# A change to a kernel

A Trainium2 kernel in Tile for eight cores. Each change is traced through the code before it is run; then its result is given, and at the end why.

## The inputs

From the reference program:

~~~python
kernel_name = 'mk_xattn_ffn_d2_seqx_r4_ba8db4'
~~~

The reference program's inputs, by name, type and shape, before any split over the cores:

~~~text
x: bfloat16 [4, 512, 512]
ctx_2048: bfloat16 [4, 512, 512]
mask_Bx1xS2_ff0: bfloat16 [4, 1, 512]
L0_ffn_Wsh_up: bfloat16 [2, 512, 256]
L0_ffn_Wsh_down: bfloat16 [2, 256, 512]
L0_ffn_Wrt_up: bfloat16 [16, 512, 256]
L0_ffn_Wrt_down: bfloat16 [16, 256, 512]
L0_ffn_W_router: bfloat16 [512, 16]
L1_xattn_Wq: bfloat16 [512, 2048]
L1_xattn_Wk: bfloat16 [512, 2048]
L1_xattn_Wv: bfloat16 [512, 2048]
L1_xattn_Wo: bfloat16 [2048, 512]
L1_ffn_W1: bfloat16 [2048, 512]
L1_ffn_W2: bfloat16 [512, 2048]
L1_ffn_W3: bfloat16 [2048, 512]
~~~

## The kernel

This version passes the check below.

~~~python
import functools
import numpy as np
import ml_dtypes
from concourse import bass, mybir
from concourse.libnrt import (
    TRN2_NUM_CORES_PER_NODE,
    PhysicalAddress,
    get_dma_mask_from_physical,
    logical_to_physical_core_id,
)
from concourse.kernels.custom_comms.operand import DstId, remote_transfer
F32 = mybir.dt.float32
I32 = mybir.dt.int32
BF = mybir.dt.bfloat16
AX = mybir.AxisListType
AL = mybir.AluOpType
AF = mybir.ActivationFunctionType
GROUPS = [list(range(8))]
NODE = TRN2_NUM_CORES_PER_NODE
PAIR_SPEC = ("core_a", "core_b")
ALL_SPEC = ("core_a", "core_b", "hbm")
def input_shard_spec():
    return {
        "x": (PAIR_SPEC, "hbm", None),
        "ctx_2048": (PAIR_SPEC, None, None),
        "mask_Bx1xS2_ff0": (PAIR_SPEC, None, None),
        "L1_xattn_Wk": (None, "hbm"),
        "L1_xattn_Wv": (None, "hbm"),
        "L1_ffn_W1": (ALL_SPEC, None),
        "L1_ffn_W2": (ALL_SPEC, None),
        "L1_ffn_W3": (ALL_SPEC, None),
    }
def _hadamard(n):
    h = np.array([[1.0]], dtype=np.float32)
    while h.shape[0] < n:
        h = np.block([[h, h], [h, -h]])
    return h
@functools.cache
def _same_arms():
    return [logical_to_physical_core_id(g, 0, trn_type="TRN2") for g in range(NODE)] == [
        logical_to_physical_core_id(g, 1, trn_type="TRN2") for g in range(NODE)
    ]
def _arm_target(arm, rank):
    lg = arm.logical % NODE
    tgt = lg - lg % 8 + rank
    phys = logical_to_physical_core_id(tgt, arm.node_id_4 & 1, trn_type="TRN2")
    mask = get_dma_mask_from_physical(arm.pa.phys, phys)
    pa = PhysicalAddress.from_phys(phys)
    return DstId(rid=pa.rid, pnc=pa.pnc), [e for e in range(16) if mask >> e & 1]
def kernel(tc, ins, outs):
    nc = tc.nc
    out = outs[0]
    n_arms = NODE if _same_arms() else 4 * NODE
    ident_d = nc.inline_tensor(np.eye(128, dtype=np.float32).astype(ml_dtypes.bfloat16), name="ident_b")
    had_d = nc.inline_tensor(_hadamard(128).astype(ml_dtypes.bfloat16), name="had128")
    sel = np.zeros((16, 16, 128), np.float32)
    for e in range(16):
        sel[e, e, :] = 1.0
    sel_d = nc.inline_tensor(sel.astype(ml_dtypes.bfloat16), name="sel16")
    rt = np.ones((128, 336), np.float32)
    rt[:, 0:128] = np.triu(np.ones((128, 128)), 1)
    rt[:, 256:320] = np.arange(1, 65)
    rt[:, 320:336] = np.arange(16)
    rt_d = nc.inline_tensor(rt.astype(ml_dtypes.bfloat16), name="route")
    from contextlib import ExitStack
    with ExitStack() as st:
        C = st.enter_context(tc.sbuf_pool(name="const", bufs=1))
        wk2 = st.enter_context(tc.sbuf_pool(name="work", bufs=2))
        wk4 = st.enter_context(tc.sbuf_pool(name="work4", bufs=4))
        OV = st.enter_context(tc.sbuf_pool(name="ov", bufs=1))
        turns = {}
        def ov(name, shape, dtype, off):
            return OV.tile(shape, dtype, name=name, tag="%s_%d" % (name, off), offset=off)
        def rot(name, shape, dtype, off, n, size):
            k = turns.get(name, 0)
            turns[name] = k + 1
            return OV.tile(shape, dtype, name=name, tag="%s_%d" % (name, k), offset=off + (k % n) * size)
        KB = 1024
        pmm = st.enter_context(tc.psum_pool(name="pmm", bufs=4))
        ptr = st.enter_context(tc.psum_pool(name="ptr", bufs=2))
        pac = st.enter_context(tc.psum_pool(name="pac", bufs=2))
        ET = mybir.EngineType
        st.enter_context(tc.manual_schedule(engines={ET.PE, ET.Pool, ET.SP}))
        early = ExitStack()
        early.enter_context(tc.manual_schedule(engines={ET.PE, ET.Pool, ET.SP, ET.Activation, ET.DVE}))
        x_bf = ov("x_bf", [128, 2, 512], BF, 90 * KB)
        nc.sync.dma_start(out=x_bf[:], in_=ins["x"][0].rearrange("(t p) f -> p t f", p=128))
        identb = C.tile([128, 128], BF, name="identb")
        nc.scalar.dma_start(out=identb[:], in_=ident_d[:])
        ctx = ov("ctx", [128, 4, 512], BF, 48 * KB)
        ctx_src = ins["ctx_2048"][0].rearrange("(t p) f -> p t f", p=128)
        nc.sync.dma_start(out=ctx[:, 0:2], in_=ctx_src[:, 0:2])
        nc.sync.dma_start(out=ctx[:, 2:4], in_=ctx_src[:, 2:4])
        wk_src = ins["L1_xattn_Wk"][:].rearrange("(c p) f -> p c f", p=128)
        wv_src = ins["L1_xattn_Wv"][:].rearrange("(c p) f -> p c f", p=128)
        Wk = [C.tile([128, 4, 512], BF, name="Wk%d" % i, tag="wkv%d" % i) for i in range(2)]
        Wv = [C.tile([128, 4, 512], BF, name="Wv%d" % i, tag="wkv%d" % (2 + i)) for i in range(2)]
        nc.sync.dma_start(out=Wk[0][:, :, 0:256], in_=wk_src[:, :, 0:256])
        nc.sync.dma_start(out=Wk[0][:, :, 256:512], in_=wk_src[:, :, 256:512])
        nc.sync.dma_start(out=Wk[1][:], in_=wk_src[:, :, 512:1024])
        bias_b = ov("bias_b", [128, 512], BF, 114 * KB)
        nc.sync.dma_start(out=bias_b[:], in_=ins["mask_Bx1xS2_ff0"][0, 0].partition_broadcast(128))
        nc.sync.dma_start(out=Wv[0][:], in_=wv_src[:, :, 0:512])
        nc.sync.dma_start(out=Wv[1][:], in_=wv_src[:, :, 512:1024])
        pid = nc.sync.partition_id()
        hb = nc.sync.snap(pid % 2)
        warm = C.tile([128, 512], BF, name="warm")
        nc.vector.memset(warm[:], 0.0)
        nhalf = C.tile([128, 1], F32, name="nhalf")
        nc.gpsimd.memset(nhalf[:], -0.5)
        ones2 = C.tile([2, 128], F32, name="ones2")
        nc.gpsimd.memset(ones2[:], 1.0)
        amall = C.tile([2, 8, 1], F32, name="amall")
        Kown = C.tile([128, 8, 512], BF, name="Kown")
        Vown = C.tile([128, 4, 1024], BF, name="Vown")
        Kpeer = C.tile([128, 8, 512], BF, name="Kpeer")
        Vpeer = C.tile([128, 4, 1024], BF, name="Vpeer")
        ccA = tc.collective(replica_groups=GROUPS, shared_outs=[amall[:], Kpeer[:], Vpeer[:]], sems=2)
        cc = ccA.__enter__()
        def ln_a(xt):
            s6 = wk4.tile([128, 6], F32, name="s6")
            nc.vector.bn_stats(out=s6[:], in_=xt)
            mv = wk4.tile([128, 2], F32, name="mv")
            nc.vector.bn_aggr(out=mv[:], in_=s6[:])
            rs = wk4.tile([128, 1], F32, name="rs")
            ve = wk4.tile([128, 1], F32, name="ve")
            nc.vector.tensor_scalar(out=ve[:], in0=mv[:, 1:2], scalar1=1e-5, scalar2=None, op0=AL.add)
            nc.gpsimd.tensor_tensor(out=rs[:], in0=ve[:], in1=nhalf[:], op=AL.pow)
            return mv, rs
        def normed(xt, mr, dst):
            nc.vector.tensor_scalar(
                out=dst, in0=xt, scalar1=mr[0][:, 0:1], scalar2=mr[1][:], op0=AL.subtract, op1=AL.mult
            )
        def ln_pre(xt):
            mr = ln_a(xt)
            xn = wk2.tile([128, 512], BF, name="xn")
            normed(xt, mr, xn[:])
            return xn
        def transpose4(src, dst):
            pt = ptr.tile([128, 4, 128], BF, name="pt")
            for c in range(4):
                nc.tensor.transpose(pt[:, c, :], src[:, c * 128 : (c + 1) * 128], identb[:])
            nc.vector.tensor_copy(out=dst, in_=pt[:])
        def ln_post(xn, nm):
            xT = C.tile([128, 4, 128], BF, name="xT" + nm)
            transpose4(xn, xT[:])
            return xT
        pw_ = pac.tile([128, 512], F32, name="acc")
        for i in range(9):
            nc.tensor.matmul(pw_[:], lhsT=warm[:, 0:128], rhs=warm[:], start=True, stop=True)
        identf = C.tile([128, 128], F32, name="identf")
        nc.vector.tensor_copy(out=identf[:], in_=identb[:])
        y = ov("y", [128, 2, 512], F32, 60 * KB)
        am = C.tile([128, 2], F32, name="am")
        s6 = [wk4.tile([128, 6], F32, name="s6") for _ in range(2)]
        st_ = [
            (wk4.tile([128, 2], F32, name="mv"), wk4.tile([128, 1], F32, name="rs")) for _ in range(2)
        ]
        ve = [wk4.tile([128, 1], F32, name="ve") for _ in range(2)]
        for t in range(2):
            nc.vector.bn_stats(out=s6[t][:], in_=x_bf[:, t, :])
        for t in range(2):
            nc.vector.bn_aggr(out=st_[t][0][:], in_=s6[t][:])
        for t in range(2):
            nc.vector.tensor_scalar(out=ve[t][:], in0=st_[t][0][:, 1:2], scalar1=1e-5, scalar2=None, op0=AL.add)
            nc.gpsimd.tensor_tensor(out=st_[t][1][:], in0=ve[t][:], in1=nhalf[:], op=AL.pow)
        nc.vector.tensor_reduce(
            out=am[:, 1:2], in_=ctx[:], axis=AX.XY, op=AL.max, apply_absolute_value=True
        )
        for t in range(2):
            normed(x_bf[:, t, :], st_[t], y[:, t, :])
        nc.vector.tensor_reduce(out=am[:, 0:1], in_=y[:], axis=AX.XY, op=AL.max, apply_absolute_value=True)
        ctxT = ov("ctxT", [128, 4, 512], BF, 68 * KB)
        for k2 in range(2):
            for c2 in range(2):
                pt = (pmm if k2 else ptr).tile([128, 2, 2, 128], BF, name="mm" if k2 else "pt")
                for c in range(2):
                    for k in range(2):
                        cc_ = 2 * c2 + c
                        nc.tensor.transpose(
                            pt[:, c, k, :], ctx[:, 2 * k2 + k, cc_ * 128 : (cc_ + 1) * 128], identb[:]
                        )
                nc.scalar.copy(
                    ctxT[:, 2 * c2 : 2 * c2 + 2, k2 * 256 : (k2 + 1) * 256], pt[:].rearrange("p c k b -> p c (k b)")
                )
        kps = {}
        def k_head(h, c0=0, c1=4):
            if c0 == 0:
                kps[h] = pmm.tile([128, 512], F32, name="mm")
            p = kps[h]
            for c in range(c0, c1):
                nc.tensor.matmul(
                    p[:], lhsT=Wk[h // 4][:, c, (h % 4) * 128 : (h % 4 + 1) * 128], rhs=ctxT[:, c, :],
                    start=c == 0, stop=c == 3,
                )
            if c1 == 4:
                nc.scalar.copy(Kown[:, h, :], p[:])
        def v_part(i):
            hf, kt = i // 4, i % 4
            p = pmm.tile([128, 512], F32, name="mm")
            for c in range(4):
                nc.tensor.matmul(
                    p[:], lhsT=ctxT[:, c, kt * 128 : (kt + 1) * 128], rhs=Wv[hf][:, c, :],
                    start=c == 0, stop=c == 3,
                )
            nc.scalar.copy(Vown[:, kt, hf * 512 : (hf + 1) * 512], p[:])
        pk = [pmm.tile([128, 512], F32, name="mm") for _ in range(2)]
        for k2 in range(2):
            for h in range(2):
                for c in range(4):
                    nc.tensor.matmul(
                        pk[h][:, k2 * 256 : (k2 + 1) * 256], lhsT=Wk[0][:, c, h * 128 : (h + 1) * 128],
                        rhs=ctxT[:, c, k2 * 256 : (k2 + 1) * 256], start=c == 0, stop=c == 3,
                    )
        for h in range(2):
            nc.scalar.copy(Kown[:, h, :], pk[h][:])
        k_head(2)
        k_head(3, 0, 2)
        pam = pac.tile([2, 128], F32, name="acc")
        nc.tensor.matmul(pam[:], lhsT=am[:], rhs=identf[:], start=True, stop=True)
        amloc = C.tile([2, 1], F32, name="amloc")
        nc.vector.tensor_reduce(out=amloc[:], in_=pam[:], axis=AX.X, op=AL.max)
        inc = cc.remote_dma_broadcast_einops(
            amall[:], amloc[:], remote_sem=cc.sems[0], repeat="R p f -> S p R f"
        )
        gate = ov("gate", [2, 1024], BF, 0)
        nc.gpsimd.tensor_copy(out=gate[:, 0:1], in_=amloc[:])
        cc.wait_inc(cc.sems[0], inc, acquire=[amall[:]])
        xb = ov("xb", [128, 2, 512], F32, 64 * KB)
        for t in range(2):
            nc.gpsimd.tensor_tensor(out=xb[:, t, :], in0=x_bf[:, t, :], in1=bias_b[:], op=AL.add)
        k_head(3, 2, 4)
        gm = C.tile([2, 1], F32, name="gm")
        nc.vector.tensor_reduce(out=gm[:], in_=amall[:].rearrange("p a b -> p (a b)"), axis=AX.X, op=AL.max)
        gd = C.tile([2, 2], F32, name="gd")
        nc.vector.tensor_scalar(out=gd[:], in0=identf[0:2, 0:2], scalar1=gm[:, 0:1], scalar2=None, op0=AL.mult)
        k_head(4)
        pg = pac.tile([128, 2], F32, name="acc")
        nc.tensor.matmul(pg[:], lhsT=ones2[:], rhs=gd[:], start=True, stop=True)
        gb = C.tile([128, 2], F32, name="gb")
        nc.vector.tensor_scalar(out=gb[:], in0=pg[:], scalar1=1e-12, scalar2=None, op0=AL.max)
        rg = C.tile([128, 2], F32, name="rg")
        nc.vector.reciprocal(rg[:], gb[:])
        VK = float(2 ** 20 + 1)
        sv = C.tile([128, 2], F32, name="sv")
        nc.vector.tensor_scalar(out=sv[:], in0=rg[:], scalar1=448.0, scalar2=None, op0=AL.mult)
        inv = C.tile([128, 1], F32, name="inv")
        nc.vector.tensor_scalar(
            out=inv[:], in0=gb[:, 0:1], scalar1=gb[:, 1:2], scalar2=1.0 / (448.0 * 448.0), op0=AL.mult, op1=AL.mult
        )
        def load_up(name, src, off):
            u = ov(name, [128, 4, 256], BF, off * KB)
            nc.sync.dma_start(out=u[:], in_=src.rearrange("(c p) f -> p c f", p=128))
            return u
        def load_down(name, src, off):
            d = ov(name, [128, 2, 512], BF, off * KB)
            nc.sync.dma_start(out=d[:], in_=src.rearrange("(c p) f -> p c f", p=128))
            return d
        su, sd, ru, rd = [], [], [], []
        su.append(load_up("su0", ins["L0_ffn_Wsh_up"][0], 0))
        Wr = C.tile([128, 4, 16], BF, name="Wr")
        nc.sync.dma_start(out=Wr[:], in_=ins["L0_ffn_W_router"][:].rearrange("(c p) f -> p c f", p=128))
        cst = C.tile([128, 336], BF, name="cst")
        nc.sync.dma_start(out=cst[:], in_=rt_d[:])
        W2 = ov("W2", [64, 2048], BF, 56 * KB)
        nc.sync.dma_start(out=W2[:], in_=ins["L1_ffn_W2"][:])
        W13 = ov("W13", [128, 2, 2, 512], BF, 52 * KB)
        nc.sync.dma_start(out=W13[:, 0], in_=ins["L1_ffn_W1"][:].rearrange("(t p) f -> p t f", p=128))
        su.append(load_up("su1", ins["L0_ffn_Wsh_up"][1], 2))
        nc.sync.dma_start(out=W13[:, 1], in_=ins["L1_ffn_W3"][:].rearrange("(t p) f -> p t f", p=128))
        had = C.tile([128, 128], BF, name="had")
        nc.sync.dma_start(out=had[:], in_=had_d[:])
        for i in range(2):
            sd.append(load_down("sd%d" % i, ins["L0_ffn_Wsh_down"][i], 4 + 2 * i))
        for e in range(16):
            ru.append(load_up("ru%d" % e, ins["L0_ffn_Wrt_up"][e], 8 + 2 * e))
        Wq = C.tile([128, 2, 4, 1024], BF, name="Wq")
        wq_src = ins["L1_xattn_Wq"][:].rearrange("(c p) f -> p c f", p=128)
        ctxq = ov("ctxq", [128, 4, 512], BF, 72 * KB)
        xq = ov("xq", [128, 2, 512], BF, 92 * KB)
        M0 = float(1.5 * 2 ** 14)
        def q_scale(src, k):
            z = rot("qz", [128, 512], F32, 98 * KB, 6, 2 * KB)
            nc.scalar.activation(z[:], src, AF.Copy, scale=sv[:, k : k + 1])
            return z
        def q_pool_a(z):
            t1 = rot("qt", [128, 512], F32, 110 * KB, 2, 2 * KB)
            nc.scalar.mul(t1[:], z[:], VK)
            d = rot("qd", [128, 512], F32, 76 * KB, 6, 2 * KB)
            nc.gpsimd.tensor_tensor(out=d[:], in0=t1[:], in1=z[:], op=AL.subtract)
            return t1, d
        def q_pool(z):
            t1, d = q_pool_a(z)
            nc.gpsimd.tensor_tensor(out=d[:], in0=t1[:], in1=d[:], op=AL.subtract)
            return d
        def q_a(z):
            d = rot("qd", [128, 512], F32, 76 * KB, 6, 2 * KB)
            nc.vector.scalar_tensor_tensor(
                out=d[:], in0=z[:], scalar=VK, in1=z[:], op0=AL.mult, op1=AL.subtract
            )
            return d
        def q_b(z, d):
            nc.vector.scalar_tensor_tensor(
                out=d[:], in0=z[:], scalar=VK, in1=d[:], op0=AL.mult, op1=AL.subtract
            )
        def q_c(d, dst):
            nc.vector.tensor_scalar(out=dst, in0=d[:], scalar1=M0, scalar2=M0, op0=AL.add, op1=AL.subtract)
        def q_d(dst):
            nc.vector.tensor_scalar(out=dst, in0=dst, scalar1=448.0, scalar2=-448.0, op0=AL.min, op1=AL.max)
        xqT = ov("xqT", [128, 2, 4, 128], BF, 94 * KB)
        x1 = C.tile([128, 2, 512], F32, name="x1")
        def l0_mm(t):
            p = pac.tile([128, 512], F32, name="acc")
            for n, c in enumerate((0, 3, 2, 1)):
                nc.tensor.matmul(p[:], lhsT=xqT[:, t, c, :], rhs=ctxq[:, c, :], start=n == 0, stop=n == 3)
            return p
        def l0_add(t, p):
            nc.vector.scalar_tensor_tensor(
                out=x1[:, t, :], in0=p[:], scalar=inv[:, 0:1], in1=xb[:, t, :], op0=AL.mult, op1=AL.add
            )
        zx = q_scale(y[:, 0, :], 0)
        dx = q_a(zx)
        z3 = q_scale(ctx[:, 3, :], 1)
        d3 = q_pool(z3)
        q_b(zx, dx)
        z0 = q_scale(ctx[:, 0, :], 1)
        q_c(dx, xq[:, 0, :])
        d0 = q_a(z0)
        q_d(xq[:, 0, :])
        q_b(z0, d0)
        k_head(5)
        z2 = q_scale(ctx[:, 2, :], 1)
        d2 = q_pool(z2)
        z1 = q_scale(ctx[:, 1, :], 1)
        k_head(6)
        q_c(d0, ctxq[:, 0, :])
        q_c(d3, ctxq[:, 3, :])
        d1 = q_a(z1)
        q_d(ctxq[:, 0, :])
        q_d(ctxq[:, 3, :])
        q_b(z1, d1)
        zy = q_scale(y[:, 1, :], 0)
        k_head(7)
        ty, dy = q_pool_a(zy)
        transpose4(xq[:, 0, :], xqT[:, 0])
        v_part(0)
        q_c(d1, ctxq[:, 1, :])
        q_c(d2, ctxq[:, 2, :])
        q_d(ctxq[:, 1, :])
        q_d(ctxq[:, 2, :])
        v_part(1)
        nc.vector.tensor_tensor(out=dy[:], in0=ty[:], in1=dy[:], op=AL.subtract)
        v_part(2)
        v_part(3)
        px = l0_mm(0)
        q_c(dy, xq[:, 1, :])
        q_d(xq[:, 1, :])
        l0_add(0, px)
        v_part(4)
        pt = ptr.tile([128, 4, 128], BF, name="pt")
        for c in range(4):
            nc.tensor.transpose(pt[:, c, :], xq[:, 1, c * 128 : (c + 1) * 128], identb[:])
        nc.scalar.copy(xqT[:, 1], pt[:])
        mr0 = ln_a(x1[:, 0, :])
        v_part(5)
        px = l0_mm(1)
        xn0 = [wk2.tile([128, 512], BF, name="xn"), wk2.tile([128, 512], BF, name="xn")]
        normed(x1[:, 0, :], mr0, xn0[0][:])
        l0_add(1, px)
        v_part(6)
        xT0 = [ln_post(xn0[0], "b0"), None]
        mr1 = ln_a(x1[:, 1, :])
        wsend = ov("wsend", [128, 3, 1024], BF, 84 * KB)
        def w13_T(w):
            pt = pmm.tile([128, 4, 2, 128], BF, name="mm")
            for c in range(4):
                for hh in range(2):
                    nc.tensor.transpose(pt[:, c, hh, :], W13[:, w, hh, c * 128 : (c + 1) * 128], identb[:])
            nc.scalar.copy(wsend[:, w, :], pt[:].rearrange("p a b c -> p (a b c)"))
        w2t = ov("w2t", [128, 1024], BF, 96 * KB)
        def w2_T():
            pt = pmm.tile([128, 16, 64], BF, name="mm")
            for a in range(16):
                nc.tensor.transpose(pt[:, a, :], W2[:, a * 128 : (a + 1) * 128], identb[0:64, 0:64])
            nc.scalar.copy(w2t[:], pt[:].rearrange("p a b -> p (a b)"))
        CAP = 64
        mask, gate_v, lgs, exs, nms, pls = {}, {}, {}, {}, {}, {}
        def router_mm(t):
            pls[t] = ptr.tile([128, 16], F32, name="pt")
            for c in range(4):
                nc.tensor.matmul(pls[t][:], lhsT=xT0[t][:, c, :], rhs=Wr[:, c, :], start=c == 0, stop=c == 3)
        def router_a(t):
            lgs[t] = wk2.tile([128, 16], F32, name="lg")
            nc.vector.tensor_copy(out=lgs[t][:], in_=pls[t][:])
            m8 = wk2.tile([128, 8], F32, name="m8")
            nc.vector.max(out=m8[:], in_=lgs[t][:])
            mask[t] = wk2.tile([128, 16], BF, name="mask")
            nc.vector.tensor_scalar(out=mask[t][:], in0=lgs[t][:], scalar1=m8[:, 1:2], scalar2=None, op0=AL.is_ge)
            nms[t] = wk2.tile([128, 1], F32, name="nm")
            nc.vector.tensor_scalar(out=nms[t][:], in0=m8[:, 0:1], scalar1=-1.0, scalar2=None, op0=AL.mult)
        def router_exp(t):
            exs[t] = (wk2.tile([128, 16], F32, name="ex"), wk2.tile([128, 1], F32, name="sm"))
            nc.scalar.activation(exs[t][0][:], lgs[t][:], AF.Exp, bias=nms[t][:, 0:1], accum_out=exs[t][1][:])
        def router_b(t):
            rsm = wk2.tile([128, 1], F32, name="rsm")
            nc.vector.reciprocal(rsm[:], exs[t][1][:])
            gate_v[t] = wk2.tile([128, 16], BF, name="g2")
            nc.vector.scalar_tensor_tensor(
                out=gate_v[t][:], in0=exs[t][0][:], scalar=rsm[:, 0:1], in1=mask[t][:], op0=AL.mult, op1=AL.mult
            )
        tri, ones_b, slots = cst[:, 0:128], cst[:, 128:256], cst[:, 256:320]
        ppos, posm = {}, {}
        def positions_mm(t):
            p = ptr.tile([128, 2, 16], F32, name="pt")
            ppos[t] = p
            if t == 0:
                nc.tensor.matmul(p[:, 0, :], lhsT=tri, rhs=mask[0][:], start=True, stop=True)
            else:
                nc.tensor.matmul(p[:, 0, :], lhsT=ones_b, rhs=mask[0][:], start=True, stop=False)
                nc.tensor.matmul(p[:, 0, :], lhsT=tri, rhs=mask[1][:], start=False, stop=True)
                nc.tensor.matmul(p[:, 1, :], lhsT=ones_b, rhs=mask[0][:], start=True, stop=False)
                nc.tensor.matmul(p[:, 1, :], lhsT=ones_b, rhs=mask[1][:], start=False, stop=True)
        def positions(t):
            posm[t] = wk2.tile([128, 16], BF, name="posm")
            nc.vector.scalar_tensor_tensor(
                out=posm[t][:], in0=ppos[t][:, 0, :], scalar=1.0, in1=mask[t][:], op0=AL.add, op1=AL.mult
            )
        D = [ov("D%d" % t, [128, 16, 64], BF, (40 + 2 * t) * KB) for t in range(2)]
        Dg = [ov("Dg%d" % t, [128, 16, 64], BF, (44 + 2 * t) * KB) for t in range(2)]
        XT = [ov("XT%d" % h, [128, 4, 512], BF, (98 + 4 * h) * KB) for h in range(2)]
        GT = [ov("GT%d" % t, [128, 8, 128], BF, (106 + 2 * t) * KB) for t in range(2)]
        def one_hot(t, h):
            es = slice(8 * h, 8 * h + 8)
            nc.vector.tensor_tensor(
                out=D[t][:, es, :], in0=slots.unsqueeze(1).to_broadcast([128, 8, 64]),
                in1=posm[t][:, es].unsqueeze(2).to_broadcast([128, 8, 64]), op=AL.is_equal,
            )
        def gated(t):
            nc.gpsimd.tensor_tensor(
                out=Dg[t][:], in0=D[t][:], in1=gate_v[t][:].unsqueeze(2).to_broadcast([128, 16, 64]), op=AL.mult
            )
        pdis = {}
        def dispatch(h, c, t):
            if t == 0:
                pdis[h, c] = pmm.tile([128, 512], F32, name="mm")
            nc.tensor.matmul(
                pdis[h, c][:], lhsT=xn0[t][:, c * 128 : (c + 1) * 128],
                rhs=D[t][:, 8 * h : 8 * h + 8, :].rearrange("p a b -> p (a b)"), start=t == 0, stop=t == 1,
            )
            if t == 1:
                if c % 2 == 1:
                    nc.scalar.copy(XT[h][:, c, :], pdis[h, c][:])
                else:
                    nc.vector.tensor_copy(out=XT[h][:, c, :], in_=pdis[h, c][:])
        def combine_T(t):
            p = ptr.tile([128, 8, 128], BF, name="pt")
            for k in range(8):
                nc.tensor.transpose(
                    p[:, k, :], Dg[t][:, 2 * k : 2 * k + 2, :].rearrange("p a b -> p (a b)"), identb[:]
                )
            nc.vector.tensor_copy(out=GT[t][:], in_=p[:])
        mid = [ov("mid%d" % g, [128, 4, 2, 64], BF, (110 + g) * KB) for g in range(4)]
        def routed_up(g):
            p = pmm.tile([128, 4, 2, 64], F32, name="mm")
            for k in range(4):
                e = 4 * g + k
                for j in range(2):
                    for c in range(4):
                        nc.tensor.matmul(
                            p[:, k, j, :], lhsT=ru[e][:, c, j * 128 : (j + 1) * 128],
                            rhs=XT[e // 8][:, c, (e % 8) * 64 : (e % 8 + 1) * 64], start=c == 0, stop=c == 3,
                        )
            nc.scalar.activation(mid[g][:], p[:], AF.Gelu)
        ysb = {}
        def routed_down(p):
            y_ = pmm.tile([128, 512], F32, name="mm")
            for j in range(2):
                for q in range(2):
                    e = 2 * p + q
                    nc.tensor.matmul(
                        y_[q * 64 : (q + 1) * 64, :], lhsT=mid[e // 4][:, e % 4, j, :], rhs=rd[e][:, j, :],
                        start=j == 0, stop=j == 1,
                    )
            ysb[p] = ov("ysb%d" % p, [128, 512], BF, (24 + p) * KB)
            if p % 2 == 0:
                nc.scalar.copy(ysb[p][:], y_[:])
            else:
                nc.vector.tensor_copy(out=ysb[p][:], in_=y_[:])
        yacc = {}
        def combine(p, t):
            nc.tensor.matmul(yacc[t][:], lhsT=GT[t][:, p, :], rhs=ysb[p][:], start=False, stop=p == 7)
        sups, smid = {}, {}
        def shared_up(i, t):
            if t == 0:
                sups[i] = pac.tile([128, 2, 256], F32, name="acc")
            for j in range(2):
                for c in range(4):
                    nc.tensor.matmul(
                        sups[i][:, j, t * 128 : (t + 1) * 128], lhsT=su[i][:, c, j * 128 : (j + 1) * 128],
                        rhs=xT0[t][:, c, :], start=c == 0, stop=c == 3,
                    )
        def shared_act(i):
            smid[i] = ov("smid%d" % i, [128, 2, 256], BF, (48 + i) * KB)
            nc.scalar.activation(smid[i][:], sups[i][:], AF.Gelu)
        def shared_down(i, t):
            if i == 0:
                yacc[t] = pac.tile([128, 512], F32, name="acc")
            for j in range(2):
                nc.tensor.matmul(
                    yacc[t][:], lhsT=smid[i][:, j, t * 128 : (t + 1) * 128], rhs=sd[i][:, j, :],
                    start=(i == 0 and j == 0), stop=False,
                )
        w2_T()
        router_mm(0)
        v_part(7)
        router_a(0)
        normed(x1[:, 1, :], mr1, xn0[1][:])
        shared_up(0, 0)
        positions_mm(0)
        router_exp(0)
        positions(0)
        w13_T(0)
        xT0[1] = ln_post(xn0[1], "b1")
        shared_up(1, 0)
        router_b(0)
        router_mm(1)
        shared_up(0, 1)
        router_a(1)
        one_hot(0, 0)
        router_exp(1)
        shared_up(1, 1)
        positions_mm(1)
        positions(1)
        one_hot(1, 0)
        one_hot(0, 1)
        gated(0)
        router_b(1)
        one_hot(1, 1)
        gated(1)
        for i in range(2):
            shared_act(i)
        for c in range(4):
            dispatch(0, c, 0)
        for c in range(4):
            dispatch(0, c, 1)
        key = C.tile([1, 16], F32, name="key")
        nc.vector.scalar_tensor_tensor(
            out=key[:], in0=ppos[1][0:1, 1, :], scalar=16.0, in1=cst[0:1, 320:336], op0=AL.mult, op1=AL.add
        )
        top = C.tile([1, 8], F32, name="top")
        nc.vector.max(out=top[:], in_=key[:])
        flagi = C.tile([1, 1], I32, name="flagi")
        nc.vector.tensor_copy(out=flagi[:], in_=top[:, 0:1])
        early.close()
        fw = [ov("fw%d" % i, [128, 16, 64], F32, (76 + 4 * i) * KB) for i in range(2)]
        def fwht_w2():
            for hf in range(2):
                p = ptr.tile([128, 512], F32, name="pt")
                nc.tensor.matmul(p[:], lhsT=had[:], rhs=w2t[:, hf * 512 : (hf + 1) * 512], start=True, stop=True)
                nc.scalar.mul(
                    fw[0][:, hf * 8 : (hf + 1) * 8, :].rearrange("p a b -> p (a b)"), p[:],
                    float(1.0 / np.sqrt(2048.0)),
                )
            cur = 0
            for s in range(4):
                h = 1 << s
                src = fw[cur][:].rearrange("p (g two h) d -> p g two (h d)", two=2, h=h)
                if s < 3:
                    dst = fw[1 - cur][:].rearrange("p (g two h) d -> p g two (h d)", two=2, h=h)
                else:
                    dst = wsend[:, 2, :].rearrange("p (g two hd) -> p g two hd", two=2, hd=h * 64)
                nc.gpsimd.tensor_tensor(out=dst[:, :, 0, :], in0=src[:, :, 0, :], in1=src[:, :, 1, :], op=AL.add)
                nc.gpsimd.tensor_tensor(
                    out=dst[:, :, 1, :], in0=src[:, :, 0, :], in1=src[:, :, 1, :], op=AL.subtract
                )
                cur = 1 - cur
        CUTS = ((0, 4), (4, 8))
        fin = [C.tile([128, 8, 256], BF, name="fin%d" % i, tag="wkv%d" % i)[:] for i in range(4)]
        junk = C.tile([128, 2], F32, name="junk")
        for e in range(8):
            rd.append(load_down("rd%d" % e, ins["L0_ffn_Wrt_down"][e], 60 + 2 * e))
        nc.sync.dma_start(out=Wq[:, 0], in_=wq_src[:, :, bass.ds(hb * 1024, 1024)])
        for i in range(2):
            shared_down(i, 0)
        for c in range(4):
            dispatch(1, c, 0)
            dispatch(1, c, 1)
        fwht_w2()
        routed_up(0)
        routed_up(1)
        for e in range(8, 16):
            rd.append(load_down("rd%d" % e, ins["L0_ffn_Wrt_down"][e], 8 + 2 * (e - 8)))
        nc.sync.dma_start(out=Wq[:, 1], in_=wq_src[:, :, bass.ds((1 - hb) * 1024, 1024)])
        combine_T(0)
        combine_T(1)
        routed_up(2)
        routed_up(3)
        for p in range(8):
            routed_down(p)
        Wo = ov("Wo", [128, 2, 8, 512], BF, 48 * KB)
        wo_src = ins["L1_xattn_Wo"][:]
        for arm in tc.SwitchCoreId([mybir.EngineType.Pool], n=n_arms):
            dst, eng = _arm_target(arm, (arm.logical % 8) ^ 1)
            eng = eng[: len(eng) // 2 * 2]
            half = len(eng) // 2
            kv_inc = 2 * half
            tr = []
            for es, s_, d_ in ((eng[:half], Kown, Kpeer), (eng[half:], Vown, Vpeer)):
                tr.append(
                    remote_transfer(
                        dst_ids=[dst], dma_engine_mask=sum(1 << e for e in es),
                        remote_sem=cc.sems[1].sem,
                        src=s_[:].rearrange("p a b -> p (a b)"), dst=d_[:].rearrange("p a b -> p (a b)"),
                    )
                )
            cc.remote_dma_fused(tr)
        cc.wait_inc(cc.sems[1], kv_inc, acquire=[Kpeer[:], Vpeer[:]])
        ccA.__exit__(None, None, None)
        for p in range(8):
            combine(p, 0)
        for i in range(2):
            shared_down(i, 1)
        for p in range(8):
            combine(p, 1)
        w13_T(1)
        over = nc.values_load(flagi[0:1, 0:1], min_val=0, max_val=256 * 16 + 15)
        with tc.If(over > CAP * 16 + 15, preferred_fallthrough_block=False):
            more = wk2.tile([1, 8], F32, name="more")
            nc.vector.tensor_scalar(out=more[:], in0=top[:], scalar1=CAP * 16 + 15.5, scalar2=None, op0=AL.is_gt)
            nmore = wk2.tile([1, 1], F32, name="nmore")
            nc.vector.tensor_reduce(out=nmore[:], in_=more[:], axis=AX.X, op=AL.add)
            nmi = wk2.tile([1, 1], I32, name="nmi")
            nc.vector.tensor_copy(out=nmi[:], in_=nmore[:])
            ids = wk2.tile([1, 8], I32, name="ids")
            nc.vector.tensor_copy(out=ids[:], in_=top[:])
            nc.vector.tensor_scalar(out=ids[:], in0=ids[:], scalar1=15, scalar2=None, op0=AL.bitwise_and)
            gT = wk2.tile([16, 256], BF, name="gT")
            for t in range(2):
                rg = wk2.tile([128, 16], BF, name="rg")
                nc.vector.scalar_tensor_tensor(
                    out=rg[:], in0=posm[t][:], scalar=CAP + 0.5, in1=gate_v[t][:], op0=AL.is_gt, op1=AL.mult
                )
                pgt = ptr.tile([16, 128], BF, name="pt")
                nc.tensor.transpose(pgt[:], rg[:], identb[:])
                nc.vector.tensor_copy(out=gT[:, t * 128 : (t + 1) * 128], in_=pgt[:])
            n_more = nc.values_load(nmi[0:1, 0:1], min_val=0, max_val=8)
            with tc.For_i(0, n_more, 1) as it:
                e = nc.values_load(ids[0:1, bass.ds(it, 1)], min_val=0, max_val=15)
                u = ov("fu", [128, 4, 256], BF, 32 * KB)
                d = ov("fd", [128, 2, 512], BF, 34 * KB)
                sl = ov("fs", [16, 128], BF, 36 * KB)
                nc.sync.dma_start(
                    out=u[:], in_=ins["L0_ffn_Wrt_up"][bass.ds(e, 1)].rearrange("o (c p) f -> p (o c) f", p=128)
                )
                nc.sync.dma_start(out=sl[:], in_=sel_d[:, bass.ds(e, 1), :].rearrange("k o f -> k (o f)"))
                nc.sync.dma_start(
                    out=d[:], in_=ins["L0_ffn_Wrt_down"][bass.ds(e, 1)].rearrange("o (c p) f -> p (o c) f", p=128)
                )
                pu = pmm.tile([128, 2, 256], F32, name="mm")
                for t in range(2):
                    for j in range(2):
                        for c in range(4):
                            nc.tensor.matmul(
                                pu[:, j, t * 128 : (t + 1) * 128], lhsT=u[:, c, j * 128 : (j + 1) * 128],
                                rhs=xT0[t][:, c, :], start=c == 0, stop=c == 3,
                            )
                pgb = ptr.tile([128, 256], F32, name="pt")
                nc.tensor.matmul(pgb[:], lhsT=sl[:], rhs=gT[:], start=True, stop=True)
                fm = ov("fm", [128, 2, 256], BF, 50 * KB)
                nc.scalar.activation(fm[:], pu[:], AF.Gelu)
                for j in range(2):
                    nc.vector.tensor_tensor(out=fm[:, j, :], in0=fm[:, j, :], in1=pgb[:], op=AL.mult)
                for t in range(2):
                    r = pmm.tile([128, 512], F32, name="mm")
                    for j in range(2):
                        nc.tensor.matmul(
                            r[:], lhsT=fm[:, j, t * 128 : (t + 1) * 128], rhs=d[:, j, :], start=j == 0, stop=j == 1
                        )
                    nc.vector.tensor_tensor(out=x1[:, t, :], in0=r[:], in1=x1[:, t, :], op=AL.add)
        ln1 = ExitStack()
        ln1.enter_context(tc.manual_schedule(engines={ET.PE, ET.Pool, ET.SP, ET.Activation, ET.DVE}))
        nc.scalar.activation(junk[:, 0:1], mid[3][:, 0, 0, 0:1], AF.Exp)
        x2 = C.tile([128, 2, 512], F32, name="x2")
        nc.vector.tensor_tensor(out=x2[:, 0, :], in0=yacc[0][:], in1=x1[:, 0, :], op=AL.add)
        xn1 = [ln_pre(x2[:, 0, :])]
        for s_, off in ((0, hb * 1024), (1, (1 - hb) * 1024)):
            nc.sync.dma_start(
                out=Wo[:, s_], in_=wo_src[bass.ds(off, 1024), :].rearrange("(c p) f -> p c f", p=128)
            )
        xT1 = [C.tile([128, 4, 128], BF, name="xTc0"), None]
        pt = ptr.tile([128, 4, 128], BF, name="pt")
        for c in range(4):
            nc.tensor.transpose(pt[:, c, :], xn1[0][:, c * 128 : (c + 1) * 128], identb[:])
        nc.scalar.copy(xT1[0][:, 0:2], pt[:, 0:2])
        nc.vector.tensor_copy(out=xT1[0][:, 2:4], in_=pt[:, 2:4])
        nc.vector.tensor_tensor(out=x2[:, 1, :], in0=yacc[1][:], in1=x1[:, 1, :], op=AL.add)
        xn1.append(ln_pre(x2[:, 1, :]))
        ln1.close()
        x3 = ov("x3", [128, 2, 512], F32, 88 * KB)
        qT = ov("qT", [128, 2, 16, 128], BF, 64 * KB)
        oT = ov("oT", [128, 2, 16, 128], BF, 72 * KB)
        SC = float(1.0 / np.sqrt(128.0))
        qp = {}
        def q_head(t, h):
            if h % 4 == 0:
                if t == 0 and h % 8 == 4:
                    qp[t] = ptr.tile([128, 4, 128], F32, name="pt")
                else:
                    qp[t] = pmm.tile([128, 4, 128], F32, name="mm")
            p = qp[t]
            for c in range(4):
                nc.tensor.matmul(
                    p[:, h % 4, :], lhsT=Wq[:, h // 8, c, (h % 8) * 128 : (h % 8 + 1) * 128],
                    rhs=xT1[t][:, c, :], start=c == 0, stop=c == 3,
                )
            if h % 4 == 3:
                nc.scalar.mul(qT[:, t, h - 3 : h + 1, :], p[:], SC)
        pns, pTs, pos = {}, {}, {}
        def scores(t, h):
            Kt = (Kown if h < 8 else Kpeer)[:, h % 8, :]
            p = pmm.tile([128, 512], F32, name="mm")
            nc.tensor.matmul(p[:], lhsT=qT[:, t, h, :], rhs=Kt, start=True, stop=True)
            nmx = wk4.tile([128, 1], F32, name="nmx")
            nc.vector.tensor_reduce(out=nmx[:], in_=p[:], axis=AX.X, op=AL.max, negate=True)
            pe = rot("pe", [128, 512], BF, 94 * KB, 4, KB)
            ssum = wk4.tile([128, 1], F32, name="ssum")
            nc.scalar.activation(pe[:], p[:], AF.Exp, bias=nmx[:, 0:1], accum_out=ssum[:])
            rsu = wk4.tile([128, 1], F32, name="rsu")
            nc.vector.reciprocal(rsu[:], ssum[:])
            pn = rot("pn", [128, 512], BF, 98 * KB, 6, KB)
            nc.gpsimd.tensor_scalar(
                out=pn[:], in0=pe[:], scalar1=rsu[:, 0:1], scalar2=1.0, op0=AL.mult, op1=AL.mult
            )
            pns[t, h] = pn
        def probs_T(t, j):
            ptt = ptr.tile([128, 2, 4, 128], BF, name="pt")
            for k in range(2):
                for c in range(4):
                    nc.tensor.transpose(ptt[:, k, c, :], pns[t, 2 * j + k][:, c * 128 : (c + 1) * 128], identb[:])
            pT = rot("pT", [128, 2, 4, 128], BF, 104 * KB, 3, 2 * KB)
            nc.vector.tensor_copy(out=pT[:], in_=ptt[:])
            pTs[t, j] = pT
        def av(t, j):
            if j % 2 == 0:
                pos[t] = pac.tile([128, 4, 128], F32, name="acc")
            po = pos[t]
            for k in range(2):
                h = 2 * j + k
                Vt = Vown if h < 8 else Vpeer
                for c in range(4):
                    nc.tensor.matmul(
                        po[:, h % 4, :], lhsT=Vt[:, c, (h % 8) * 128 : (h % 8 + 1) * 128],
                        rhs=pTs[t, j][:, k, c, :], start=c == 0, stop=c == 3,
                    )
            if j % 2 == 1:
                g = j // 2
                nc.scalar.copy(oT[:, t, g * 4 : (g + 1) * 4, :], po[:])
        pw = {}
        def wo(t, hs):
            for h in hs:
                if h == 0:
                    pw[t] = pmm.tile([128, 512], F32, name="mm")
                nc.tensor.matmul(
                    pw[t][:], lhsT=oT[:, t, h, :], rhs=Wo[:, h // 8, h % 8, :], start=h == 0, stop=h == 15
                )
        def attn_out(t):
            nc.vector.tensor_tensor(out=x3[:, t, :], in0=pw[t][:], in1=x2[:, t, :], op=AL.add)
            return ln_pre(x3[:, t, :])
        steps = [(t, j) for t in range(2) for j in range(8)]
        fill = {i: [] for i in range(16)}
        q1 = list(range(16))
        for i, n in zip(range(2, 12), (2, 2, 2, 2, 2, 2, 1, 1, 1, 1)):
            for _ in range(n):
                fill[i].append(functools.partial(q_head, 1, q1.pop(0)))
        for i, hs in ((12, (0, 4)), (13, (4, 8)), (14, (8, 12)), (15, (12, 16))):
            fill[i].append(functools.partial(wo, 0, range(*hs)))
        xn2 = [None, None]
        def score_pair(i):
            t, j = steps[i]
            scores(t, 2 * j)
            scores(t, 2 * j + 1)
        def q_group(g):
            for h in range(4 * g, 4 * g + 4):
                q_head(0, h)
        q_group(0)
        q_group(1)
        score_pair(0)
        q_group(2)
        score_pair(1)
        xT1[1] = ln_post(xn1[1], "c1")
        q_group(3)
        wall = ov("wall", [128, 8, 3, 1024], BF, 0 * KB)
        ccB = tc.collective(
            replica_groups=GROUPS, shared_outs=[wall[:]] + fin, sems=4
        )
        cc = ccB.__enter__()
        inc = cc.remote_dma_broadcast_einops(
            wall[:].rearrange("p r w f -> p r (w f)"), wsend[:].rearrange("p w f -> p (w f)"),
            remote_sem=cc.sems[0], repeat="R p f -> S p R f",
        )
        cc.wait_inc(cc.sems[0], inc, acquire=[wall[:]])
        for i in range(2, 16 + 2):
            if i < 16:
                score_pair(i)
                for f in fill[i]:
                    f()
                if i == 15:
                    xn2[0] = attn_out(0)
            probs_T(*steps[i - 2])
            if i >= 3:
                av(*steps[i - 3])
        nc.scalar.activation(junk[:, 1:2], pns[1, 15][:, 0:1], AF.Silu)
        wo(1, range(0, 8))
        xT2 = [ln_post(xn2[0], "d0"), None]
        wo(1, range(8, 12))
        av(*steps[15])
        fin_src = ov("fin_src", [128, 2, 512], BF, 92 * KB)
        hid = [ov("hid%d" % t, [128, 16, 128], BF, (80 + 4 * t) * KB) for t in range(2)]
        def ffn_up(t, g):
            pg_ = pmm.tile([128, 4, 128], F32, name="mm")
            pl_ = pmm.tile([128, 4, 128], F32, name="mm")
            for w, p in ((0, pg_), (1, pl_)):
                for k in range(4):
                    hc = g * 4 + k
                    for c in range(4):
                        lo = c * 256 + (hc % 2) * 128
                        nc.tensor.matmul(
                            p[:, k, :], lhsT=wall[:, hc // 2, w, lo : lo + 128], rhs=xT2[t][:, c, :],
                            start=c == 0, stop=c == 3,
                        )
            sg = rot("sg", [128, 4, 128], BF, 110 * KB, 4, KB)
            nc.scalar.activation(sg[:], pg_[:], AF.Silu)
            nc.vector.tensor_tensor(out=hid[t][:, g * 4 : (g + 1) * 4, :], in0=sg[:], in1=pl_[:], op=AL.mult)
        def ffn_down(t, r0, nr, ks, pd):
            for a in ks:
                nc.tensor.matmul(
                    pd[:].rearrange("p (r d) -> p r d", r=nr), lhsT=hid[t][:, a, :],
                    rhs=wall[:, r0 : r0 + nr, 2, a * 64 : (a + 1) * 64], start=a == 0, stop=a == 15,
                )
        dsts = out[:].rearrange("b (s t p) f -> t p (b s) f", t=2, p=128)
        def send(t, lo, n, dst_tiles, sem):
            k = len(dst_tiles)
            w = n // k
            def engines(src, dst_phys):
                m = get_dma_mask_from_physical(src, dst_phys)
                es = [e for e in range(16) if m >> e & 1]
                return es[: min(len(es), 8) // k * k]
            for arm in tc.SwitchCoreId([mybir.EngineType.Pool, mybir.EngineType.SP], n=n_arms):
                r = arm.logical % 8
                lg_ = arm.logical % NODE
                phys = [
                    logical_to_physical_core_id(lg_ - lg_ % 8 + q, arm.node_id_4 & 1, trn_type="TRN2")
                    for q in range(8)
                ]
                if r:
                    pa = PhysicalAddress.from_phys(phys[0])
                    es = engines(arm.pa.phys, phys[0])
                    per = len(es) // k
                    cc.remote_dma_fused(
                        [
                            remote_transfer(
                                dst_ids=[DstId(rid=pa.rid, pnc=pa.pnc)],
                                dma_engine_mask=sum(1 << e for e in es[q * per : (q + 1) * per]),
                                remote_sem=sem.sem, src=fin_src[:, t, lo + q * w : lo + (q + 1) * w],
                                dst=f[:, r, 0:w],
                            )
                            for q, f in enumerate(dst_tiles)
                        ]
                    )
                else:
                    nc.sync.dma_start(
                        out=dsts[t][:, 0, lo : lo + n], in_=fin_src[:, t, lo : lo + n]
                    )
                    total = sum(len(engines(phys[q], phys[0])) for q in range(1, 8))
                    cc.wait_inc(sem, total, acquire=list(dst_tiles))
                    for q, f in enumerate(dst_tiles):
                        nc.sync.dma_start(
                            out=dsts[t][:, 1:8, lo + q * w : lo + (q + 1) * w], in_=f[:, 1:8, 0:w]
                        )
        ffn_up(0, 0)
        wo(1, range(12, 16))
        xn2[1] = attn_out(1)
        ffn_up(0, 1)
        ffn_up(0, 2)
        xT2[1] = ln_post(xn2[1], "d1")
        ffn_up(0, 3)
        ffn_up(1, 0)
        pd = pac.tile([128, 512], F32, name="acc")
        ffn_down(0, 0, 8, range(16), pd)
        nc.vector.tensor_tensor(out=fin_src[:, 0, :], in0=pd[:], in1=x3[:, 0, :], op=AL.add)
        send(0, 0, 512, fin[0:2], cc.sems[1])
        for g in range(1, 4):
            ffn_up(1, g)
        for q, (r0, r1) in enumerate(CUTS):
            pd = pac.tile([128, (r1 - r0) * 64], F32, name="acc")
            ffn_down(1, r0, r1 - r0, range(16), pd)
            sl = slice(r0 * 64, r1 * 64)
            nc.vector.tensor_tensor(out=fin_src[:, 1, sl], in0=pd[:], in1=x3[:, 1, sl], op=AL.add)
            send(1, r0 * 64, (r1 - r0) * 64, fin[2 + q : 3 + q], cc.sems[2 + q])
        ccB.__exit__(None, None, None)
~~~

## The check

Each version is built for the chip and then run in the instruction-level simulator with its race detector on. The run must end, and the outputs must be finite and agree with the reference within bounds. A version can fail by a data race, a semaphore race, a deadlock, NaN or inf, wrong values, a read of memory that it has not written, or a refusal by the build. The simulator fills memory that was never written with NaN and refuses most reads of bytes that still belong to an earlier tile. Tile gives a tile its slot at its first write; tiles of one tag take their slots in the order in which the code first writes them, while other ready work may be reordered; a deadlock over slots is found when the kernel is built.

## Change 1, to the kernel above

~~~diff
--- before.py
+++ after.py
@@ -264,7 +264,7 @@
         nc.sync.dma_start(out=cst[:], in_=rt_d[:])
         W2 = ov("W2", [64, 2048], BF, 56 * KB)
         nc.sync.dma_start(out=W2[:], in_=ins["L1_ffn_W2"][:])
-        W13 = ov("W13", [128, 2, 2, 512], BF, 52 * KB)
+        W13 = C.tile([128, 2, 2, 512], BF, name="W13")
         nc.sync.dma_start(out=W13[:, 0], in_=ins["L1_ffn_W1"][:].rearrange("(t p) f -> p t f", p=128))
         su.append(load_up("su1", ins["L0_ffn_Wsh_up"][1], 2))
         nc.sync.dma_start(out=W13[:, 1], in_=ins["L1_ffn_W3"][:].rearrange("(t p) f -> p t f", p=128))
@@ -342,8 +342,8 @@
         zy = q_scale(y[:, 1, :], 0)
         k_head(7)
         ty, dy = q_pool_a(zy)
+        v_part(0)
         transpose4(xq[:, 0, :], xqT[:, 0])
-        v_part(0)
         q_c(d1, ctxq[:, 1, :])
         q_c(d2, ctxq[:, 2, :])
         q_d(ctxq[:, 1, :])
@@ -622,7 +622,24 @@
             shared_down(i, 1)
         for p in range(8):
             combine(p, 1)
-        w13_T(1)
+        ln1 = ExitStack()
+        ln1.enter_context(tc.manual_schedule(engines={ET.PE, ET.Pool, ET.SP, ET.Activation, ET.DVE}))
+        nc.scalar.activation(junk[:, 0:1], mid[3][:, 0, 0, 0:1], AF.Exp)
+        x2 = C.tile([128, 2, 512], F32, name="x2")
+        xT1 = [C.tile([128, 4, 128], BF, name="xTc0"), None]
+        def first_tile():
+            nc.vector.tensor_tensor(out=x2[:, 0, :], in0=yacc[0][:], in1=x1[:, 0, :], op=AL.add)
+            xn = ln_pre(x2[:, 0, :])
+            pt = ptr.tile([128, 4, 128], BF, name="pt")
+            for c in range(4):
+                nc.tensor.transpose(pt[:, c, :], xn[:, c * 128 : (c + 1) * 128], identb[:])
+            nc.scalar.copy(xT1[0][:, 0:2], pt[:, 0:2])
+            nc.vector.tensor_copy(out=xT1[0][:, 2:4], in_=pt[:, 2:4])
+        first_tile()
+        for s_, off in ((0, hb * 1024), (1, (1 - hb) * 1024)):
+            nc.sync.dma_start(
+                out=Wo[:, s_], in_=wo_src[bass.ds(off, 1024), :].rearrange("(c p) f -> p c f", p=128)
+            )
         over = nc.values_load(flagi[0:1, 0:1], min_val=0, max_val=256 * 16 + 15)
         with tc.If(over > CAP * 16 + 15, preferred_fallthrough_block=False):
             more = wk2.tile([1, 8], F32, name="more")
@@ -666,7 +683,7 @@
                             )
                 pgb = ptr.tile([128, 256], F32, name="pt")
                 nc.tensor.matmul(pgb[:], lhsT=sl[:], rhs=gT[:], start=True, stop=True)
-                fm = ov("fm", [128, 2, 256], BF, 50 * KB)
+                fm = ov("fm", [128, 2, 256], BF, 40 * KB)
                 nc.scalar.activation(fm[:], pu[:], AF.Gelu)
                 for j in range(2):
                     nc.vector.tensor_tensor(out=fm[:, j, :], in0=fm[:, j, :], in1=pgb[:], op=AL.mult)
@@ -677,22 +694,8 @@
                             r[:], lhsT=fm[:, j, t * 128 : (t + 1) * 128], rhs=d[:, j, :], start=j == 0, stop=j == 1
                         )
                     nc.vector.tensor_tensor(out=x1[:, t, :], in0=r[:], in1=x1[:, t, :], op=AL.add)
-        ln1 = ExitStack()
-        ln1.enter_context(tc.manual_schedule(engines={ET.PE, ET.Pool, ET.SP, ET.Activation, ET.DVE}))
-        nc.scalar.activation(junk[:, 0:1], mid[3][:, 0, 0, 0:1], AF.Exp)
-        x2 = C.tile([128, 2, 512], F32, name="x2")
-        nc.vector.tensor_tensor(out=x2[:, 0, :], in0=yacc[0][:], in1=x1[:, 0, :], op=AL.add)
-        xn1 = [ln_pre(x2[:, 0, :])]
-        for s_, off in ((0, hb * 1024), (1, (1 - hb) * 1024)):
-            nc.sync.dma_start(
-                out=Wo[:, s_], in_=wo_src[bass.ds(off, 1024), :].rearrange("(c p) f -> p c f", p=128)
-            )
-        xT1 = [C.tile([128, 4, 128], BF, name="xTc0"), None]
-        pt = ptr.tile([128, 4, 128], BF, name="pt")
-        for c in range(4):
-            nc.tensor.transpose(pt[:, c, :], xn1[0][:, c * 128 : (c + 1) * 128], identb[:])
-        nc.scalar.copy(xT1[0][:, 0:2], pt[:, 0:2])
-        nc.vector.tensor_copy(out=xT1[0][:, 2:4], in_=pt[:, 2:4])
+            first_tile()
+        xn1 = [None]
         nc.vector.tensor_tensor(out=x2[:, 1, :], in0=yacc[1][:], in1=x1[:, 1, :], op=AL.add)
         xn1.append(ln_pre(x2[:, 1, :]))
         ln1.close()
@@ -783,6 +786,7 @@
             for h in range(4 * g, 4 * g + 4):
                 q_head(0, h)
         q_group(0)
+        w13_T(1)
         q_group(1)
         score_pair(0)
         q_group(2)
~~~

### Trace

1. Hunks in order.
 (a) `W13` moves from `ov(...)` at 52 KB to pool `C`, 2·2·512·2 = 4096 bytes per partition.
 (b) `v_part(0)` goes before `transpose4(xq[:, 0, :], xqT[:, 0])`; tags "mm" and "pt".
 (c) `w13_T(1)` leaves its place after `combine(p, 1)`. There `ln1` opens, with the `junk` Exp, `x2`, `xT1`, `first_tile()` and the two `Wo` loads, all now ahead of the `tc.If`.
 (d) `fm` moves from 50 KB to 40 KB.
 (e) After the `For_i`, inside the If, `first_tile()` is called again. The old block is removed and `xn1 = [None]`.
 (f) `w13_T(1)` runs between `q_group(0)` and `q_group(1)`.

2. Does `C` still fit with 4096 more bytes? In bytes, slots padded to 32:
 - `identb` 256, wkv tags 16384 (the `fin` tiles share them), `warm` 1024, `nhalf`/`ones2`/`amall` 576.
 - K and V, own and peer, 32768; six xT tiles 6144; `identf` 512; eight small scalars 256.
 - `Wr`, `cst`, `had` 1056; `Wq` 16384; `x1` 4096; `key`, `top`, `flagi`, `junk` 160; `x2` 4096; `W13` 4096.
 The sum is 87808. `OV` reaches furthest with `bias_b`, 114 KB + 1 KB = 117760. "work" has xn 2048, router tiles 704 and overflow tiles 1344, total 4096. "work4" has seven tags of 4·32, total 896. Altogether 210560. The Trainium skill's SBUF page gives about 208 KiB usable after the descriptor scratch, 212992. About 2432 bytes remain. Any scratch a collective takes is not printed; on the printed lines it fits.

3. Hunk (b). Could the swap jam slots? "mm" has four buffers. `v_part(0)` follows `k_head(4)` to `k_head(7)`, so it takes `k_head(4)`'s slot, freed by that head's `nc.scalar.copy(Kown...)`. That copy precedes the `zy` and `ty` work on ACT. ACT order does not change, because `transpose4` evacuates on DVE. On DVE, the copy into `xqT[:, 0]` still stands after `q_b(z1, d1)` and before `q_c(d1, ...)`. The PE now does 16 matmuls before the transposes, and those matmuls need only `ctxT` and `Wv[0]`. No instruction in that chain needs `xqT`, so there is no cycle.

4. Hunk (c), `Wo` loads. `Wo` covers 48–64 KB. Earlier holders:
 - `ctx` 48–52, consumed by quantisation;
 - `smid` 48–50, last read by `shared_down(i, 1)`, printed before the loads;
 - `W2` 56–60, read by `w2_T`;
 - `y` 60–64, and `rd0`, `rd1` at 60–64, read by `routed_down(0)`.
 Was `W13` at 52–56 a live holder, since `w13_T(1)` now reads it after the load? It would have been; hunk (a) takes it out of that range. All remaining readers precede the DMA in code, so the tracked releases can be waited on without a cycle.

5. Does anything inside the If still write into 48–64 KB? The old `fm` at 50 KB would have overwritten loaded `Wo`. It now takes 40–41 KB. That range was `D[0]` (40–42), whose readers are `gated(0)` and the `dispatch` calls, all earlier. `fu` 32–34, `fd` 34–36 and `fs` at 36 KB are clear of it. `wall` (0–48) arrives later through `ccB`, and already covered `fu`, `fd` and `fs`, so `fm` joins the same set of tiles that must be released first.

6. `first_tile()` before the If. It reads `yacc[0]` after `combine(7, 0)`, whose matmul has `stop=p == 7`, and `x1`, which `l0_add` wrote. `xn` takes the third turn of a two-buffer tag, after `xn0[0]`, whose last reader is `dispatch(1, 3, 0)`. `pt` is bf16 4·128, 1 KB, one bank; its readers on ACT and DVE share that bank, and the dependency tracking orders same-bank pairs of engines. `xT1[0]` is written whole: 0:2 by ACT, 2:4 by DVE.

7. Branch taken. The loop adds to `x1[:, t, :]` for each overflowing expert. Is the early `x2[:, 0]` then stale? The call `first_tile()` stands at the If body's indent, after the `For_i`, and rewrites `x2[:, 0, :]` from `yacc[0]` plus the final `x1`, and then both halves of `xT1[0]`. `yacc[0]` is still intact: the next "acc" tile is allocated in `av`, later. `x2[:, 1]` is computed after the If. With the branch not taken, the first call's values stand. Both paths give the same formula as the old block.

8. Slots in the If: the second `xn` is the fourth turn, after `xn0[1]`, read by `dispatch(1, 3, 1)`; the later `ln_pre(x2[:, 1, :])` takes the first call's slot after its transposes. The wk4 tags have four buffers and their earlier holders are read. Pool's `pow` reads SBUF operands only, `ve` and `nhalf`, so it is legal. Pool now works inside the If; which engines `values_load` serves is not printed, but its call names no subset.

9. `ln1` now spans the If. The outer manual schedule on PE, Pool and SP spans it too, and `ln1` opens and closes outside the If at the same level. With ACT and DVE in code order, does any line wait on a later one? Order on DVE: x2 add, stats, xT1 copy, overflow work, second x2 add; on ACT: `junk`, xT1 half, Gelu, xT1 half. Each input is produced earlier in the text.

10. `xn1[0]` is now None. Its only old reader was the removed transpose; later only `xn1[1]` is used. The inner `pt` and `xn` are local.

11. Hunk (f). `w13_T(1)` reads `W13[:, 1]`, DMA-loaded, and writes `wsend[:, 1]`, 86–88 KB. No tile takes 84–90 KB before the broadcast: `qT` is 64–72, `oT` 72–80, and `hid[1]` and `x3` come later. The broadcast of `wsend` is printed after `q_group(3)`, so all three parts have a writer first. "mm" turns are q0, w13, two scores, then `q_group(2)`; the last needs q0's `nc.scalar.mul`, which depends only on earlier PE work. The w13 tile is 4·2·128·2 = 2048 bytes, one bank.

12. Weighing. The riskiest new access is the `Wo` load ahead of the If, against `W13` and `fm`; `W13 = C.tile(...)` and `fm` at 40 KB close it. Stale overflow values are closed by the second `first_tile()`. What remains is the space margin of about 2.4 KB and builder behaviour around the conditional rewrite. The forecast is a pass.

Verdict before the run: it passes the check (chance of passing: 82 in 100).

### Result

The version passed the check.

## Why change 1 passed

A near version deadlocked:

~~~text
concourse.bass_interp.DeadlockException: Deadlock detected!
Tile Wo_951 (needed by I-1510, InstDMACopy from kernel.py::640) is waiting for a slot of tag 'Wo_49152' of pool 'ov' (bufs=1); live tiles on the bytes of that tag's free slots: W13_283.
If tiles on the same bytes must be live at the same time, give one of them other bytes, for example with offset= or a larger ring window.
Core 0, ins I-1511, InstDMACopy from kernel.py::640 deadlocked waiting for instruction I-1510, InstDMACopy from kernel.py::640 to start in instruction I-1511
[cut]
~~~

From that version to this one:

~~~diff
--- before.py
+++ after.py
@@ -265,5 +265,5 @@
         W2 = ov("W2", [64, 2048], BF, 56 * KB)
         nc.sync.dma_start(out=W2[:], in_=ins["L1_ffn_W2"][:])
-        W13 = ov("W13", [128, 2, 2, 512], BF, 52 * KB)
+        W13 = C.tile([128, 2, 2, 512], BF, name="W13")
         nc.sync.dma_start(out=W13[:, 0], in_=ins["L1_ffn_W1"][:].rearrange("(t p) f -> p t f", p=128))
         su.append(load_up("su1", ins["L0_ffn_Wsh_up"][1], 2))
@@ -684,5 +684,5 @@
                 pgb = ptr.tile([128, 256], F32, name="pt")
                 nc.tensor.matmul(pgb[:], lhsT=sl[:], rhs=gT[:], start=True, stop=True)
-                fm = ov("fm", [128, 2, 256], BF, 50 * KB)
+                fm = ov("fm", [128, 2, 256], BF, 40 * KB)
                 nc.scalar.activation(fm[:], pu[:], AF.Gelu)
                 for j in range(2):
~~~

The place where this change could most easily break is the move of the `Wo` loads ahead of the `tc.If` while `w13_T(1)` moves behind them. `Wo` covers 48 to 64 KB of pool "ov". In the kernel before the change `W13` lay at 52 KB, inside that range, and `w13_T(1)`, its last reader, stood before the loads, so its bytes came free.

With the reader later and `W13` still at 52 KB, the load needs a slot that only a later instruction can release. The near version's message says this: `Wo_951` is "waiting for a slot of tag 'Wo_49152'" and the live tile is `W13_283`. That later instruction is likely the transposes of `w13_T(1)`; the message names only the tile. The rule, from the message, is that tiles on the same bytes cannot be live together.

`W13 = C.tile([128, 2, 2, 512], BF, name="W13")` gives those weights other bytes. `fm` at 50 KB lay in the same range and its first write would have had to wait for the last use of `Wo`, which comes later in the code; at 40 KB it does not. Its own failure is not run: the message names `W13` alone.

Values stay right because the `first_tile()` call after the `For_i` rewrites `x2[:, 0, :]` and `xT1[0]` from the final `x1`.

On a chip. No chip run of this version is shown, and a pass in the simulator leaves that open.

The trace in hindsight. The forecast was right. Step 4 decided it: it asked whether `W13` was a live holder at 52–56 KB and closed that with hunk (a); step 5 did the same for `fm`, and step 7 closed the stale overflow values.

Step 11 is false in "No tile takes 84–90 KB before the broadcast": `fw[1]` holds 80–84 KB, but `qd` (76 KB, six slots of 2 KB) reaches 88 KB and `x_bf` begins at 90 KB. The `qd` tiles are read out before `wsend` is written, so its conclusion stands. Step 3 is false in "16 matmuls": `v_part(0)` issues four, one for each `c` in `range(4)`; its argument about slots and order does not need the count. Step 5 is wrong in "would have overwritten": as the message shows for `Wo`, a tile whose bytes a live tile holds waits for a slot and does not overwrite. Step 2 rests on a collective scratch that is not printed; its sum, 210560, recounts, and the pass settles that the space suffices. The pass also settles that the conditional rewrite builds; whether the drawn inputs take the branch is not printed, so the values on that path rest on the code.

To carry over. When a load into fixed-offset bytes moves ahead of a conditional and a reader of an older tile moves behind it, list every tile on those bytes that is read or first written after the load, inside the branch too.
